# A change to a kernel

A Trainium2 kernel in raw Bass. Each change is traced through the code before it is run; then its result is given, and at the end why.

## The inputs

From the reference program:

~~~python
kernel_name = 'mk_prb_d1_jaxref_r4_42e5b3'
~~~

The reference program's inputs, by name, type and shape:

~~~text
L0_attn_x: float32 [8, 512, 256]
L0_attn_in_proj_w: float32 [512, 256]
L0_attn_in_proj_b: float32 [512]
L0_attn_conv_w: float32 [256, 1, 4]
L0_attn_conv_b: float32 [256]
L0_attn_bc_w: float32 [32, 256]
L0_attn_bc_b: float32 [32]
L0_attn_dt_w: float32 [256, 256]
L0_attn_dt_b: float32 [256]
L0_attn_A_log: float32 [256, 16]
L0_attn_D: float32 [256]
L0_attn_out_w: float32 [256, 256]
L0_attn_out_b: float32 [256]
L0_attn_ln_g: float32 [256]
L0_attn_ln_b: float32 [256]
L0_ffn_rw1: float32 [256, 256]
L0_ffn_rb1: float32 [256]
L0_ffn_rw2: float32 [256, 8]
L0_ffn_rb2: float32 [8]
L0_ffn_we1: float32 [8, 256, 1024]
L0_ffn_be1: float32 [8, 1024]
L0_ffn_we2: float32 [8, 1024, 256]
L0_ffn_be2: float32 [8, 256]
~~~

## The kernel

This version passes the check below. Parts that the changes do not touch are left out, as marked.

~~~python
from contextlib import ExitStack
import concourse.bass as bass
from concourse import mybir
from concourse.alu_op_type import AluOpType as ALU
ACT = mybir.ActivationFunctionType
AX = mybir.AxisListType
F32 = mybir.dt.float32
BF16 = mybir.dt.bfloat16
I32 = mybir.dt.int32
P = 128
B, L, D = 8, 512, 256
KD = D // P
NST, TAPS = 16, 4
E, H, TOPK = 8, 1024, 2
KH = H // P
TOK = B * L
TT = TOK // P
TB = L // P
EPS = 1e-5
MT = TOPK * TOK // P + E - 1
STEPS = 9
assert STEPS * B - 1 == MT
MC = MT + 3
PARTS = 96
BW = H + D
WBUF = 3
RING = 4
DECAYS = 4
REPS = 3
HBUF = 2
assert STEPS % WBUF == 0
C_INB, C_CW, C_CB, C_DTB, C_D, C_AL, C_RB1, C_BCB, NCOL = 0, 4, 12, 14, 16, 18, 50, 52, 53
NBC = 2 * NST
W_IN, W_BC, W_DT, W_OUT, NW = 0, 512, 544, 800, 1056
K_ID, K_IOTA, K_J, K_128, K_RST, K_TOK, K_PAD, NK = 0, 128, 256, 256 + MC, 288 + MC, 544 + MC, 576 + MC, 577 + MC
def held(eng, value):
    return value if isinstance(value, int) else eng.to_reg(value)
def build(nc, x, cols, rows, wmix, wroute, brows, we1, we2, consts, constb, out):
    ctx = ExitStack()
    with ctx:
        def sb(name, shape, dt=F32):
            return ctx.enter_context(nc.sbuf_tensor(name, shape, dt))
        def sem(name):
            return ctx.enter_context(nc.semaphore(name))
        psum = {n: ctx.enter_context(nc.psum_tensor("ps_" + n, [P, 512], F32))
                for n in ("up0", "up1", "yx", "fr")}
        u = ctx.enter_context(nc.psum_tensor("ps_u", [P, KD, L], F32))
        psum["before"], psum["totals"] = u[:, 0, :], u[:, 1, :]
        drive = ctx.enter_context(nc.psum_tensor("ps_drive", [P, KD, L], F32))
        psum["tr0"], psum["tr1"] = drive[:, 0, :], drive[:, 1, :]
        xn_d = nc.dram_tensor("xn_scratch", [TOK, D], F32, kind="Internal").ap()
        bc_d = nc.dram_tensor("bc_scratch", [B * NST, 2 * L], F32, kind="Internal").ap()
        xnt_d = nc.dram_tensor("xnt_scratch", [B * P, KD * L], F32, kind="Internal").ap()
# ... lines 54 to 68 left out
        mv = sb("mv", [P, TB, 2])
        rstd = sb("rstd", [P, TB])
# ... lines 71 to 75 left out
        gs, dtt = gd[:, 0, :, :], gd[:, 1, :, :]
# ... lines 77 to 82 left out
        rep = sb("rep", [P, REPS, 2, L])
        kbuf = rep[:, 0, :, :].rearrange("p r l -> p (r l)")
        th = rep[:, 1, :, :].rearrange("p r l -> p (r l)")
        ht = sb("ht", [P, HBUF, KH, P])
        bup = bpart[:, 0:H].rearrange("p (e c) -> p e c", c=P)
        yo = sb("yo", [P, D])
        rt_i = sb("rt_i", [P, TB], I32)
        scrap = sb("scrap", [P, 4])
        rt_t = sb("rt_t", [P, TB])
        RSQ = 12
        def rsqrt_part(dve, n, res, var, ti, tf, done, c):
            if n > 0:
                dve.wait_ge(done, c + n)
            if n == 0:
                dve.tensor_scalar(var, var, EPS, None, ALU.add).then_inc(done, 1)
            elif n == 1:
                dve.tensor_single_scalar(ti, var.bitcast(I32), 1, ALU.logical_shift_right).then_inc(done, 1)
            elif n == 2:
                dve.tensor_scalar(res.bitcast(I32), ti, -1.0, float(0x5F3759DF), ALU.mult, ALU.add).then_inc(done, 1)
            elif n % 3 == 0:
                dve.tensor_tensor(tf, res, res, ALU.mult).then_inc(done, 1)
            elif n % 3 == 1:
                dve.scalar_tensor_tensor(tf, tf, -0.5, var, ALU.mult, ALU.mult).then_inc(done, 1)
            else:
                dve.scalar_tensor_tensor(res, tf, 1.5, res, ALU.add, ALU.mult).then_inc(done, 1)
        def rsqrt(dve, res, var, ti, tf, done, c):
            for n in range(RSQ):
                rsqrt_part(dve, n, res, var, ti, tf, done, c)
            dve.wait_ge(done, c + RSQ)
        s_const = sem("s_const")
        s_w = sem("s_w")
        s_w1 = [sem(f"s_w1_{q}") for q in range(WBUF)]
        def flat(a):
            return a.rearrange("p k l -> p (k l)")
# ... lines 117 to 139 left out
        XP = 4
# ... lines 141 to 169 left out
                def store(h, q):
                    sync.wait_ge(s_xn, h * 8 + 4 * q + 4)
                    sync.dma_start(xn_v[h * 2 + q], xnb[q]).then_inc(s_xn_stored[q], 16)
                    sync.wait_ge(s_xt_copied, h * 4 + 2 * q + 2)
                    sync.dma_start(xnt_v[h * 2 + q], xtb[q]).then_inc(s_xt_stored[q], 16)
# ... lines 175 to 193 left out
                def statistics(n):
                    if n % 2 == 0:
                        dve.wait_ge(s_x[n // 2], 16)
                    for t in range(n * TB, n * TB + TB):
                        dve.bn_stats(stat1[:, t, :], xall[:, t, :]).then_inc(s_stats, 1)
                    dve.wait_ge(s_stats, n * TB + TB)
                    for t in range(n * TB, n * TB + TB):
                        dve.bn_aggr(mv1[:, t, :], stat1[:, t, :]).then_inc(s_meanvar, 1)
                def invert(piece):
                    at = slice(piece * 2 * TB, (piece + 1) * 2 * TB)
                    dve.wait_ge(s_meanvar, (piece + 1) * 2 * TB)
                    rsqrt(dve, rstd1[:, at], mv1[:, at, 1], ti1[:, at], tf1[:, at], s_rsqrt, piece * RSQ)
                def norm(h, q):
                    if h > 0:
                        dve.wait_ge(s_xn_stored[q], h * 16)
                        dve.wait_ge(s_turned, (h * 2 + q) * 2 - 2)
                        dve.wait_ge(s_residual, h * 2 + q - 1)
                    for j in range(TB):
                        t = (h * 2 + q) * TB + j
                        dve.tensor_scalar(xnb[q][:, j, :], xall[:, t, :], mv1[:, t, 0:1], rstd1[:, t:t + 1],
                                          ALU.subtract, ALU.mult).then_inc(s_xn, 1)
# ... lines 215 to 232 left out
                def turn(h, q):
                    pe.wait_ge(s_xn, h * 8 + 4 * q + 4)
                    pe.wait_ge(s_xt_copied, h * 4 + 2 * q)
                    for k in range(KD):
                        ps = psum[f"up{k}"]
                        for j in range(TB):
                            mm = pe.transpose(ps[:, j * P:(j + 1) * P], xnb[q][:, j, k * P:(k + 1) * P], ident[:, :])
                        mm.then_inc(s_turned, 1)
                def route(h, q):
                    pe.wait_ge(s_xt_copied, h * 4 + 2 * q + 2)
                    pe.wait_ge(s_route_hidden, h * 4 + 2 * q)
                    for m in range(KD):
                        for k in range(KD):
                            mm = pe.matmul(psum[f"tr{m}"][:, :], wr[:, k, m * P:(m + 1) * P], xtb[q][:, k, :],
                                           start=(k == 0), stop=(k == KD - 1))
                        mm.then_inc(s_route_mm, 1)
                def logits(h, q):
                    pe.wait_ge(s_route_hidden, h * 4 + 2 * q + 2)
                    pe.wait_ge(s_logits, h * 2 + q + 1)
                    for j in range(TB):
                        for k in range(KD):
                            mm = pe.matmul(psum["yx"][:, j * E:(j + 1) * E], rv[q][:, k, j * P:(j + 1) * P],
                                           wr[:, k, 256:264], start=(k == 0), stop=(k == KD - 1))
                    mm.then_inc(s_logits_mm, 1)
# ... lines 257 to 281 left out
                def copy_xt(h, q):
                    act.wait_ge(s_xt_stored[q], h * 16)
                    for k in range(KD):
                        act.wait_ge(s_turned, h * 4 + 2 * q + k + 1)
                        act.activation(xtb[q][:, k, :], psum[f"up{k}"][:, :], ACT.Copy).then_inc(s_xt_copied, 1)
                def hidden(h, q):
                    for m in range(KD):
                        act.wait_ge(s_route_mm, h * 4 + 2 * q + m + 1)
                        act.activation(rv[q][:, m, :], psum[f"tr{m}"][:, :], ACT.Silu,
                                       bias=col[:, C_RB1 + m:C_RB1 + m + 1]).then_inc(s_route_hidden, 1)
                def copy_logits(h, q):
                    act.wait_ge(s_logits_mm, h * 2 + q + 1)
                    act.activation(logit[:, bass.ts(h * 2 + q, TB), :],
                                   psum["yx"][:, 0:TB * E].rearrange("p (j e) -> p j e", e=E),
                                   ACT.Copy).then_inc(s_logits, 1)
# ... lines 297 to 319 left out
        KT = TOPK * TT
# ... lines 321 to 326 left out
        CH = 8
        NCH = KT // CH
# ... lines 329 to 344 left out
        s_sum = sem("s_sum")
        s_scanned = sem("s_scanned")
        s_a = sem("s_a")
        s_pad = sem("s_pad")
        s_xnt = sem("s_xnt")
        s_xtok = sem("s_xtok")
        s_fr_ready = sem("s_fr_ready")
        s_fr_read = sem("s_fr_read")
        s_tap0 = sem("s_tap0")
        s_taps = sem("s_taps")
        s_ln_shift = sem("s_ln_shift")
        s_conv = sem("s_conv")
        s_bc_stored = sem("s_bc_stored")
        s_rep = [sem(f"s_rep{q}") for q in range(REPS)]
        s_softplus = sem("s_softplus")
        s_dt = sem("s_dt")
        s_dtx = sem("s_dtx")
        s_y_start = sem("s_y_start")
        s_y_gated = sem("s_y_gated")
        s_times_b = sem("s_times_b")
# ... lines 365 to 367 left out
        s_ln_meanvar = sem("s_ln_meanvar")
        s_ln_rsqrt = sem("s_ln_rsqrt")
# ... lines 370 to 380 left out
        CT = KD * (TAPS - 1)
        IN = 8
        NU = NST // IN
# ... lines 384 to 394 left out
        front = {use: n for n, use in enumerate(uses)}
        def positive(n):
            return not isinstance(n, int) or n > 0
        with nc.Block() as block:
            @block.sync
            def _(sync):
                def load_xnt(b):
                    sync.wait_ge(s_fr_ready, front["gate", b - 1, 1] + 1)
                    sync.dma_start(xnt, xnt_v[b]).then_inc(s_xnt, 16)
                def load_xtok(b):
                    sync.wait_ge(s_out_rows, (b + B) * 16)
                    sync.dma_start(xtok[:, :, :], xn_v[b]).then_inc(s_xtok, 16)
# ... lines 407 to 415 left out
                def load_w1(b, i):
                    j, q = b * STEPS + i, i % WBUF
                    e = sync.value_load(te_i[0:1, bass.ds(j, 1)], min_val=0, max_val=E - 1)
                    if positive(b) or i >= WBUF:
                        sync.wait_ge(s_up_ready, j * 2 - 2 * WBUF + 2)
                    sync.dma_start(w1s[:, q, :, :],
                                   we1[bass.ds(e, 1)].rearrange("o (k p) h -> p (o k) h", p=P)).then_inc(s_w1[q], 16)
                def store_bc(b):
                    sync.wait_ge(s_fr_read, front["bc", b, 0] + 1)
                    sync.dma_start(bc_d.rearrange("(b n) (r l) -> b (n r) l", n=NST, r=2)[b], bcs[:, :]).then_inc(s_bc_stored, 16)
                def load_rep(g):
                    if g >= REPS:
                        sync.wait_ge(s_times_c, g - REPS + 1)
                    sync.wait_ge(s_bc_stored, (g // NST + 1) * 16)
                    sync.dma_start(rep[:, g % REPS, :, :].rearrange("p r l -> p (r l)"),
                                   bc_d[g].partition_broadcast(P)).then_inc(s_rep[g % REPS], 16)
# ... lines 432 to 453 left out
            def _(pool):
                def gather(j):
                    pool.wait_ge(s_tables, 2)
                    if j > 0:
                        pool.wait_ge(s_x_turned, j)
                    pool.indirect_dma_start(xg[:, :], None, xn_d[:, :],
                                            bass.IndirectOffsetOnAxis(ap=gid[:, j:j + 1], axis=0)).then_inc(s_gathered, 16)
                def scatter(s, b, i):
                    if s > 0:
                        pool.wait_ge(s_scattered, s * 16)
                    if i == 5:
                        pool.wait_ge(s_out_rows, (b + B) * 16)
                    pool.wait_ge(s_weighed, s + 1)
                    pool.indirect_dma_start(out[:, :], bass.IndirectOffsetOnAxis(ap=sid[:, s:s + 1], axis=0), yo[:, :], None,
                                            bounds_check=TOK - 1, oob_is_err=False,
                                            compute_op=ALU.add).then_inc(s_scattered, 16)
                def add_state(b, i, r):
                    g = b * NST + i * NU + r
                    if i == 0 and r == 0:
                        pool.wait_ge(s_y_start, (b + 1) * KD)
                    if positive(g):
                        pool.wait_ge(s_sum, g)
                    pool.wait_ge(s_times_c, g + 1)
                    pool.tensor_tensor(y[:, :, :], y[:, :, :], ring[:, g % RING, :, :],
                                       ALU.add).then_inc(s_sum, 1)
                def finish(b):
                    pool.wait_ge(s_ln_normed, (b + 1) * TB)
                    pool.tensor_tensor(xtok[:, :, :], xtok[:, :, :],
                                       gam[:, :].unsqueeze(1).to_broadcast([P, TB, D]), ALU.mult).then_inc(s_ln_scaled, 1)
                def add_out(b, tiles, scaled):
                    pool.wait_ge(s_scattered, tiles * 16)
                    pool.wait_ge(s_ln_scaled, scaled)
                    pool.dma_start(out_v[b], xtok[:, :, :], accum_op=ALU.add).then_inc(s_out_rows, 16)
                def step(b, i, prev=None, last=False):
                    s = b * STEPS + i
                    if i < IN:
                        add_state(b, i, 0)
                    if not (last and i >= STEPS - 4):
                        gather(s + 3)
                    if not (last and i == STEPS - 1):
                        scatter(s, b, i)
                    if i < IN and not (last and i == IN - 1):
                        add_state(b, i, 1)
                    if i == 4 and prev is not None:
                        finish(prev)
                        add_out(prev, s + 1, prev + 1)
                pool.wait_ge(s_bias_in, 48)
                pool.wait_ge(s_const_rows, 48)
                n = [0]
                def link(ins):
                    n[0] += 1
                    ins.then_inc(s_bias_step, 1)
                    pool.wait_ge(s_bias_step, n[0])
# ... lines 507 to 517 left out
                def weights_in(i, q, first=False):
# ... lines 519 to 523 left out
                    if q == 1:
                        pool.tensor_tensor(ov[q][:, :, 0, :], oa[q],
                                           idv[:, bass.ts(i * 2 + q, CH)].unsqueeze(2).to_broadcast([P, CH, MC]),
                                           ALU.mult).then_inc(s_ids_in[1], 1)
                    pool.tensor_tensor(ov[q][:, :, 1, :], oa[q],
                                       wv[:, bass.ts(i * 2 + q, CH)].unsqueeze(2).to_broadcast([P, CH, MC]),
                                       ALU.mult).then_inc(s_weights_in, 1)
                weights_in(0, 0, True)
                weights_in(0, 1, True)
# ... lines 533 to 542 left out
                add_out(B - 1, MT, B - 1 + TB)
                pool.wait_ge(s_gathered, 16 * MT)
                pool.wait_ge(s_scattered, 16 * MT)
                pool.wait_ge(s_out_rows, 16 * 2 * B)
            @block.scalar
            def _(act):
                act.activation(aneg, aneg, ACT.Exp).then_inc(s_a, 1)
                def conv_in(b, m, f):
                    act.wait_ge(s_fr_ready, f + 1)
                    if positive(b):
                        act.wait_ge(s_dt, b)
                    act.activation(xsv[:, m, :], psum["fr"][:, :], ACT.Identity,
                                   bias=col[:, C_INB + m:C_INB + m + 1]).then_inc(s_fr_read, 1)
                    if positive(b):
                        act.wait_ge(s_dtx, b)
                    else:
                        act.wait_ge(s_pad, 1)
                    act.wait_ge(s_fr_read, f + 1)
                    w = C_CW + TAPS * m
                    act.activation(xc[:, m, :], xs[:, m, 0:L], ACT.Identity, scale=col[:, w:w + 1],
                                   bias=col[:, C_CB + m:C_CB + m + 1]).then_inc(s_tap0, 1)
                def gate_in(b, m, f):
                    if positive(b) and m == 0:
                        act.wait_ge(s_y_gated, b)
                    act.wait_ge(s_fr_ready, f + 1)
                    act.activation(gs[:, m, :], psum["fr"][:, :], ACT.Silu,
                                   bias=col[:, C_INB + KD + m:C_INB + KD + m + 1]).then_inc(s_fr_read, 1)
                def conv_act(b):
                    act.wait_ge(s_taps, (b + 1) * CT)
                    for m in range(KD):
                        act.activation(xc[:, m, :], xc[:, m, :], ACT.Silu).then_inc(s_conv, 1)
                def bc_in(b, f):
                    act.wait_ge(s_fr_ready, f + 1)
                    if b > 0:
                        act.wait_ge(s_bc_stored, b * 16)
                    act.activation(bcs[:, :], psum["fr"][0:NBC, :], ACT.Identity,
                                   bias=col[0:NBC, C_BCB:C_BCB + 1]).then_inc(s_fr_read, 1)
                def dt_in(b, m, f):
                    act.wait_ge(s_fr_ready, f + 1)
                    if m == 0 and b > 0:
                        act.wait_ge(s_dt, b)
                    elif m == 0:
                        act.wait_ge(s_link, 1)
                        act.wait_ge(s_bias_step, 3)
                    act.activation(sp[:, m, :], psum["fr"][:, :], ACT.Abs,
                                   bias=col[:, C_DTB + m:C_DTB + m + 1]).then_inc(s_softplus, 1)
                    act.activation(xsv[:, m, :], psum["fr"][:, :], ACT.Identity,
                                   bias=col[:, C_DTB + m:C_DTB + m + 1]).then_inc(s_fr_read, 1)
                def exp_dt(b):
                    act.wait_ge(s_softplus, b * 4 + 2)
                    act.activation(sp[:, :, :], sp[:, :, :], ACT.Exp, scale=-1.0).then_inc(s_softplus, 1)
                def ln_dt(b):
                    act.wait_ge(s_softplus, b * 4 + 3)
                    act.activation(sp[:, :, :], sp[:, :, :], ACT.Ln, bias=1.0).then_inc(s_softplus, 1)
                def start_sum(b):
                    if b > 0:
                        act.wait_ge(s_fr_ready, front["out", b - 1, 1] + 1)
                    else:
                        act.wait_ge(s_tables, 2)
                    act.wait_ge(s_conv, (b + 1) * KD)
                    for m in range(KD):
                        act.activation(y[:, m, :], xc[:, m, :], ACT.Copy, scale=col[:, C_D + m:C_D + m + 1]).then_inc(s_y_start, 1)
                def decay(b, i, r):
                    g = b * NST + i * NU + r
                    if i == 0 and r == 0:
                        act.wait_ge(s_dt, b + 1)
                    act.wait_ge(s_scanned, g + 1)
                    for k in range(KD):
                        n = i * NU + r
                        act.activation(da[:, g % DECAYS, k, 1:], dtt[:, k, 1:], ACT.Exp,
                                       scale=aneg[:, k, n:n + 1]).then_inc(s_decay, 1)
                def copy_x(j):
                    act.wait_ge(s_x_turned, j + 1)
                    if positive(j):
                        act.wait_ge(s_up_ready, j * 2)
                    act.activation(xgt[:, :, :], tr_x.rearrange("p (k c) -> p k c", k=KD), ACT.Copy).then_inc(s_x_copied, 1)
                tables = [0]
                def table_of(func):
                    n = tables[0]
                    if n >= 4:
                        act.wait_ge(s_table, n - 3)
                    act.activation(scrap[:, n % 4:n % 4 + 1], col[:, 0:1], func).then_inc(s_table, 1)
                    tables[0] += 1
                def hidden(j, h):
                    act.wait_ge(s_up_ready, j * 2 + h + 1)
                    if h == 0 and j >= HBUF:
                        act.wait_ge(s_down_ready, j - HBUF + 1)
                    act.activation(ht[:, j % HBUF, 4 * h:4 * h + 4, :],
                                   psum[f"up{h}"][:, :].rearrange("p (k c) -> p k c", c=P),
                                   ACT.Silu).then_inc(s_hidden, 1)
                def weigh(j):
                    act.wait_ge(s_down_ready, j + 1)
                    if positive(j):
                        act.wait_ge(s_scattered, j * 16)
                    act.activation(yo[:, :], yx_y, ACT.Copy, scale=wslot[:, bass.ds(j, 1)]).then_inc(s_weighed, 1)
                def normalise(b):
                    act.wait_ge(s_ln_shift, b + 1)
                    for j in range(TB):
                        act.activation(xtok[:, j, :], xtok[:, j, :], ACT.Identity, scale=rstd[:, j:j + 1],
                                       bias=rt_t[:, j:j + 1]).then_inc(s_ln_normed, 1)
                def step(b, i):
                    s = b * STEPS + i
                    prepare = b < B - 1
                    if i + 1 < IN:
                        decay(b, i + 1, 0)
                    if i == 8 and prepare:
                        ln_dt(b + 1)
                    if s + 1 < MT:
                        table_of(ACT.Silu)
                        for h in range(2):
                            hidden(s + 1, h)
                    if i in (0, 1):
                        gate_in(b, i, front["gate", b, i])
                    if i == 0 and b > 0:
                        start_sum(b)
                    if i in (2, 3) and prepare:
                        conv_in(b + 1, i - 2, front["in", b + 1, i - 2])
                    if i == 4 and prepare:
                        conv_act(b + 1)
                    if i == 5 and prepare:
                        bc_in(b + 1, front["bc", b + 1, 0])
                    if i in (6, 7) and prepare:
                        dt_in(b + 1, i - 6, front["dt", b + 1, i - 6])
                    table_of(ACT.Exp)
                    if i + 1 < IN:
                        decay(b, i + 1, 1)
                    if i == 8 and prepare:
                        for r in range(NU):
                            decay(b + 1, 0, r)
                    if s + 2 < MT:
                        copy_x(s + 2)
                    if s < MT:
                        weigh(s)
                    if i == 3 and b > 0:
                        normalise(b - 1)
                    if i == 7 and prepare:
                        exp_dt(b + 1)
                conv_in(0, 0, 0)
                conv_in(0, 1, 1)
                act.wait_ge(s_diff, 1)
                act.activation(e2[:, 0:TT], l01[:, 0:TT], ACT.Exp).then_inc(s_exp2, 1)
                conv_act(0)
                bc_in(0, 2)
                dt_in(0, 0, 3)
                dt_in(0, 1, 4)
# ... lines 688 to 702 left out
            def _(dve):
                dve.memset(xs[:, :, 0:TAPS - 1], 0.0).then_inc(s_pad, 1)
                dve.wait_ge(s_a, 1)
                dve.tensor_scalar(aneg, aneg, -1.0, None, ALU.mult).then_inc(s_a, 1)
                dve.wait_ge(s_pad, 1)
                def tap(b, m, t):
                    if t == 1:
                        dve.wait_ge(s_tap0, b * KD + m + 1)
                    else:
                        dve.wait_ge(s_taps, b * CT + (TAPS - 1) * m + t - 1)
                    w = C_CW + TAPS * m + t
                    dve.scalar_tensor_tensor(xc[:, m, :], xs[:, m, t:t + L], col[:, w:w + 1], xc[:, m, :],
                                             ALU.mult, ALU.add).then_inc(s_taps, 1)
                def inputs(b):
                    if positive(b):
                        dve.wait_ge(s_decay, b * NST * KD)
                    dve.wait_ge(s_softplus, b * 4 + 4)
                    dve.scalar_tensor_tensor(dtt[:, :, :], xsv, 0.0, sp[:, :, :], ALU.max, ALU.add).then_inc(s_dt, 1)
                    dve.wait_ge(s_dt, b + 1)
                    dve.wait_ge(s_conv, (b + 1) * KD)
                    dve.tensor_tensor(u[:, :, :], xc, dtt[:, :, :], ALU.mult).then_inc(s_dtx, 1)
                def times_b(g):
                    if g % NST == 0:
                        dve.wait_ge(s_dtx, g // NST + 1)
                    dve.wait_ge(s_rep[g % REPS], (g // REPS + 1) * 16)
                    if g > 0:
                        dve.wait_ge(s_times_c, g)
                    dve.tensor_tensor(drive[:, :, :], u[:, :, :],
                                      rep[:, g % REPS, 0:1, :].to_broadcast([P, KD, L]), ALU.mult).then_inc(s_times_b, 1)
                def scan(g):
                    dve.wait_ge(s_times_b, g + 1)
                    dve.wait_ge(s_decay, g * 2 + 2)
                    states = drive[:, :, :].rearrange("p k l -> p (k l)")
                    dve.tensor_tensor_scan(states, da[:, g % DECAYS, :, :].rearrange("p k l -> p (k l)"), states, 0.0,
                                           ALU.mult, ALU.add).then_inc(s_scanned, 1)
                def times_c(g):
                    dve.wait_ge(s_scanned, g + DECAYS + 1)
                    if g >= RING:
                        dve.wait_ge(s_sum, g - RING + 1)
                    dve.tensor_tensor(ring[:, g % RING, :, :], drive[:, :, :],
                                      rep[:, g % REPS, 1:2, :].to_broadcast([P, KD, L]), ALU.mult).then_inc(s_times_c, 1)
                def gated(b):
                    dve.wait_ge(s_sum, (b + 1) * NST)
                    dve.wait_ge(s_fr_read, front["gate", b, 1] + 1)
                    dve.tensor_tensor(y[:, :, :], y[:, :, :], gs[:, :, :], ALU.mult).then_inc(s_y_gated, 1)
                def add_xn(b, half):
                    if half == 0:
                        dve.wait_ge(s_xtok, b * 16 + 16)
                    dve.wait_ge(s_fr_ready, front["out", b, half] + 1)
                    two = xtok[:, 2 * half:2 * half + 2, :]
                    dve.tensor_tensor(two, two, psum["fr"][:, :].rearrange("p (j d) -> p j d", j=2), ALU.add).then_inc(s_fr_read, 1)
                def statistics(b, j):
                    if j % 2 == 0:
                        dve.wait_ge(s_fr_read, front["out", b, j // 2] + 1)
                    dve.bn_stats(stat[:, j, :], xtok[:, j, :]).then_inc(s_ln_stats, 1)
                def mean_var(b):
                    counted = held(dve, b * TB + TB)
                    dve.wait_ge(s_a, 2)
                    dve.wait_ge(s_ln_stats, counted)
                    for j in range(TB):
                        dve.bn_aggr(mv[:, j, :], stat[:, j, :]).then_inc(s_ln_meanvar, 1)
                def invert(b, n):
                    if n == 0:
                        dve.wait_ge(s_ln_meanvar, b * TB + TB)
                    rsqrt_part(dve, n, rstd[:, :], mv[:, :, 1], rt_i[:, :], rt_t[:, :], s_ln_rsqrt, b * RSQ)
                def shift(b):
                    dve.wait_ge(s_ln_rsqrt, (b + 1) * RSQ)
                    dve.scalar_tensor_tensor(rt_t[:, :], mv[:, :, 0], -1.0, rstd[:, :], ALU.mult,
                                             ALU.mult).then_inc(s_ln_shift, 1)
                def between(b, i, k):
                    last = b - 1
                    if i == 0 and k == 0 and last >= 0:
                        gated(last)
                    if i == 0 and k == 4 and last >= 0:
                        add_xn(last, 0)
                    if i == 0 and k == 7 and last >= 0:
                        add_xn(last, 1)
                    if i == 1 and k in (4, 5, 6, 7) and last >= 0:
                        statistics(last, k - 4)
                    if i == 2 and k == 0 and last >= 0:
                        mean_var(last)
                    if i == 2 and last >= 0:
                        for n in range(RSQ // 8 * k + min(k, RSQ % 8), RSQ // 8 * (k + 1) + min(k + 1, RSQ % 8)):
                            invert(last, n)
                    if i == 3 and k == 0 and last >= 0:
                        shift(last)
                    if i in (2, 3) and k >= 5 and b < B - 1:
                        tap(b + 1, i - 2, k - 4)
                def step(b, i):
                    for r in range(NU):
                        g = b * NST + i * NU + r
                        times_b(g)
                        between(b, i, 4 * r)
                        scan(g)
                        between(b, i, 4 * r + 1)
                        times_c(g)
                        between(b, i, 4 * r + 2)
                        between(b, i, 4 * r + 3)
                steps = [0]
                def link(ins):
                    steps[0] += 1
                    ins.then_inc(s_link, 1)
                    dve.wait_ge(s_link, steps[0])
# ... lines 806 to 850 left out
                link(dve.tensor_tensor(slot, slot, psum["before"][:, 0:256].rearrange("p (e t) -> p e t", e=E), ALU.add))
# ... lines 852 to 865 left out
                link(dve.reciprocal(wv[:, 0:TT], l01[:, TT:2 * TT]))
                dve.tensor_tensor(wv[:, TT:2 * TT], e2[:, 0:TT], wv[:, 0:TT], ALU.mult).then_inc(s_values, 1)
                def one_hot(i, q, first=False):
                    if not first:
# ... lines 870 to 879 left out
                    if q == 0:
                        dve.wait_ge(s_tile_onehot, i * 2 + 1)
                        dve.tensor_tensor(ov[q][:, :, 0, :], oa[q],
                                          idv[:, bass.ts(i * 2, CH)].unsqueeze(2).to_broadcast([P, CH, MC]),
                                          ALU.mult).then_inc(s_ids_in[0], 1)
                for q in range(2):
                    dve.wait_ge(s_xn_stored[q], 16 * B // 2)
# ... lines 887 to 899 left out
                dve.tensor_copy(wslot[:, :], psum["up0"][:, MC:2 * MC]).then_inc(s_tables, 1)
                dve.tensor_scalar(gid[:, :], ids, k_pad, float(TOK - 1), ALU.add, ALU.min).then_inc(s_tables, 1)
                for r in range(DECAYS):
                    dve.memset(da[:, r, :, 0], 0.0).then_inc(s_scanned, 1)
                for b in range(B):
                    inputs(b)
                    for i in range(IN):
                        step(b, i)
                dve.wait_ge(s_times_c, B * NST)
                dve.wait_ge(s_sum, B * NST - 1)
                dve.tensor_tensor(y[:, :, :], y[:, :, :], ring[:, (B * NST - 1) % RING, :, :], ALU.add).then_inc(s_sum, 1)
                gated(B - 1)
                for half in range(2):
                    add_xn(B - 1, half)
                    for j in range(2):
                        statistics(B - 1, 2 * half + j)
                mean_var(B - 1)
                for n in range(RSQ):
                    invert(B - 1, n)
                dve.wait_ge(s_ln_rsqrt, B * RSQ)
                for j in range(TB):
                    dve.tensor_scalar(xtok[:, j, :], xtok[:, j, :], mv[:, j, 0:1], rstd[:, j:j + 1],
                                      ALU.subtract, ALU.mult).then_inc(s_ln_normed, 1)
                for j in range(TB):
                    dve.wait_ge(s_ln_normed, (B - 1) * TB + j + 1)
                    dve.tensor_tensor(xtok[:, j, :], xtok[:, j, :], gam[:, :], ALU.mult).then_inc(s_ln_scaled, 1)
            @block.tensor
            def _(pe):
                def project(at, rows_out, f, src):
                    if positive(f):
                        pe.wait_ge(s_fr_read, f)
                    for k in range(KD):
                        mm = pe.matmul(psum["fr"][0:rows_out, :], wm[:, k, at:at + rows_out], src[:, k, :],
                                       start=(k == 0), stop=(k == KD - 1))
                    mm.then_inc(s_fr_ready, 1)
                def proj_in(b, m, f):
                    if m == 0:
                        pe.wait_ge(s_xnt, b * 16 + 16)
                    project(W_IN + m * P, P, f, xnt)
                def proj_bc(b, f):
                    pe.wait_ge(s_conv, b * KD + KD)
                    project(W_BC, NBC, f, xc)
                def proj_dt(m, f):
                    project(W_DT + m * P, P, f, xc)
                def proj_out(b, half):
                    pe.wait_ge(s_y_gated, b + 1)
                    pe.wait_ge(s_fr_read, front["out", b, half])
                    for c in range(2):
                        j = 2 * half + c
                        dst = psum["fr"][:, c * D:(c + 1) * D]
                        pe.matmul(dst, sel[:, E:E + 1].to_broadcast([PARTS, P]), bpart[:, H:BW],
                                  start=True, stop=False)
                        for k in range(KD):
                            mm = pe.matmul(dst, y[:, k, j * P:(j + 1) * P], wm[:, k, W_OUT:W_OUT + D],
                                           start=False, stop=(k == KD - 1))
                    mm.then_inc(s_fr_ready, 1)
                def turn_x(j):
                    pe.wait_ge(s_gathered, j * 16 + 16)
                    if positive(j):
                        pe.wait_ge(s_hidden, j * 2 - 1)
                    for k in range(KD):
                        mm = pe.transpose(tr_x[:, k * P:(k + 1) * P], xg[:, k * P:(k + 1) * P], ident[:, :])
                    mm.then_inc(s_x_turned, 1)
                def expert(j):
                    return pe.value_load(te_i[0:1, bass.ds(j, 1)], min_val=0, max_val=E - 1)
                def up(b, i, e, h):
                    j, q = b * STEPS + i, i % WBUF
                    if h == 0:
                        pe.wait_ge(s_x_copied, j + 1)
                        pe.wait_ge(s_w1[q], b * (16 * STEPS // WBUF) + 16 * (i // WBUF) + 16)
                    if positive(j):
                        pe.wait_ge(s_hidden, j * 2 - 1 + h)
                    bank = psum[f"up{h}"]
                    pe.matmul(bank[:, :], bup[:, bass.ds(e, 1), :],
                              sel[:, 4 * h:4 * h + 4].unsqueeze(2).to_broadcast([PARTS, 4, P]),
                              start=True, stop=False)
                    for c in range(4):
                        at = (4 * h + c) * P
                        for k in range(KD):
                            mm = pe.matmul(bank[:, c * P:(c + 1) * P], w1s[:, q, k, at:at + P], xgt[:, k, :],
                                           start=False, stop=(c == 3 and k == KD - 1))
                    mm.then_inc(s_up_ready, 1)
                def down(j, e, half):
                    if half == 0:
                        if positive(j):
                            pe.wait_ge(s_weighed, j)
                        else:
                            pe.wait_ge(s_w, 16 * E)
                        pe.matmul(yx_y, sel[:, bass.ds(e, 1)].to_broadcast([PARTS, P]), bpart[:, H:BW],
                                  start=True, stop=False)
                    pe.wait_ge(s_hidden, j * 2 + half + 1)
                    for k in range(half * KH // 2, (half + 1) * KH // 2):
                        mm = pe.matmul(yx_y, ht[:, j % HBUF, k, :], w2[:, bass.ds(e, 1), k, :], start=False, stop=(k == KH - 1))
                    if half == 1:
                        mm.then_inc(s_down_ready, 1)
                def step(b, i, e, e_next):
                    s = b * STEPS + i
                    prepare = b < B - 1
                    if s + 1 < MT:
                        up(b, i + 1, e_next, 0)
                    if i == 0 and b > 0:
                        proj_out(b - 1, 1)
                    if i == 1:
                        proj_in(b, KD + 1, front["gate", b, 1])
                    if i in (2, 3) and prepare:
                        proj_in(b + 1, i - 2, front["in", b + 1, i - 2])
                    if i == 5 and prepare:
                        proj_bc(b + 1, front["bc", b + 1, 0])
                    if i in (6, 7) and prepare:
                        proj_dt(i - 6, front["dt", b + 1, i - 6])
                    if s + 1 < MT:
                        up(b, i + 1, e_next, 1)
                    e_after = expert(s + 2) if s + 2 < MT else None
                    if i == 0:
                        proj_in(b, KD, front["gate", b, 0])
                    if s < MT:
                        down(s, e, 0)
                        if s + 2 < MT:
                            turn_x(s + 2)
                        down(s, e, 1)
                    if i == 8:
                        proj_out(b, 0)
                    return e_next, e_after
                pe.wait_ge(s_wmix, 16)
                proj_in(0, 0, 0)
# ... lines 1025 to 1027 left out
                pe.matmul(psum["totals"][:, 0:256], ones, both, start=True, stop=True).then_inc(s_counts, 1)
                def place(i, q, a, first, last):
                    return pe.matmul(psum["up0"][:, 0:2 * MC], ob[q][:, a, :],
                                     ov[q][:, a, :, :].rearrange("p v c -> p (v c)"), start=first, stop=last)
                def chunk(i, q, first, last):
                    pe.wait_ge(s_pos_onehot, i * 2 + q + 1)
                    pe.wait_ge(s_ids_in[q], i + 1)
                    pe.wait_ge(s_weights_in, i * 2 + q + 1)
                    for a in range(CH):
                        mm = place(i, q, a, first and a == 0, last and a == CH - 1)
                    mm.then_inc(s_placed, 1)
# ... lines 1039 to 1061 left out
_ORDER = ("x", "cols", "rows", "wmix", "wroute", "brows", "we1", "we2", "consts", "constb")
def kernel(**inputs):
# ... lines 1064 to 1068 left out
    def by_part(v):
        return v.reshape(-1, P).T
    def rows_of(w):
        return w.reshape(KD, P, -1).transpose(1, 0, 2)
# ... lines 1073 to 1096 left out
        np.eye(P, dtype=np.float32), one * p, one * np.arange(MC, dtype=np.float32),
# ... lines 1098 to 1103 left out
    for name in _ORDER:
        v = np.ascontiguousarray(lay[name])
        arrays[f"in_{name}"] = v
        args.append(nc.dram_tensor(f"in_{name}", v.shape, mybir.dt.from_np(v.dtype), kind="ExternalInput").ap())
    res = nc.dram_tensor("out_0", (TOK, D), F32, kind="ExternalOutput").ap()
# ... lines 1109 to 1112 left out
~~~

## The check

Each version is built for the chip and then run in the instruction-level simulator with its race detector on. The run must end, and the outputs must be finite and agree with the reference within bounds. A version can fail by a data race, a semaphore race, a deadlock, NaN or inf, wrong values, a read of memory that it has not written, or a refusal by the build. The simulator fills memory that was never written with NaN and refuses most reads of bytes that still belong to an earlier tile.

## Change 1, to the kernel above

~~~diff
--- before.py
+++ after.py
@@ -89,6 +89,7 @@
         rt_i = sb("rt_i", [P, TB], I32)
         scrap = sb("scrap", [P, 4])
         rt_t = sb("rt_t", [P, TB])
+        rt_l = sb("rt_l", [P, TB])
         RSQ = 12
         def rsqrt_part(dve, n, res, var, ti, tf, done, c):
             if n > 0:
@@ -352,7 +353,10 @@
         s_fr_read = sem("s_fr_read")
         s_tap0 = sem("s_tap0")
         s_taps = sem("s_taps")
-        s_ln_shift = sem("s_ln_shift")
+        s_ln_eps = sem("s_ln_eps")
+        s_ln_log = sem("s_ln_log")
+        s_ln_seed = sem("s_ln_seed")
+        s_ln_newton = sem("s_ln_newton")
         s_conv = sem("s_conv")
         s_bc_stored = sem("s_bc_stored")
         s_rep = [sem(f"s_rep{q}") for q in range(REPS)]
@@ -476,6 +480,28 @@
                     pool.wait_ge(s_times_c, g + 1)
                     pool.tensor_tensor(y[:, :, :], y[:, :, :], ring[:, g % RING, :, :],
                                        ALU.add).then_inc(s_sum, 1)
+                def gated(b):
+                    pool.wait_ge(s_sum, (b + 1) * NST)
+                    pool.wait_ge(s_fr_read, front["gate", b, 1] + 1)
+                    pool.tensor_tensor(y[:, :, :], y[:, :, :], gs[:, :, :], ALU.mult).then_inc(s_y_gated, 1)
+                def add_eps(b):
+                    var = mv[:, :, 1]
+                    pool.wait_ge(s_ln_meanvar, (b + 1) * TB)
+                    pool.tensor_scalar(var, var, EPS, None, ALU.add).then_inc(s_ln_eps, 1)
+                def newton(b):
+                    pool.wait_ge(s_ln_seed, b + 1)
+                    pool.wait_ge(s_ln_eps, b + 1)
+                    pool.tensor_tensor(rt_t[:, :], rstd[:, :], rstd[:, :], ALU.mult).then_inc(s_ln_newton, 1)
+                    pool.wait_ge(s_ln_newton, b * 6 + 1)
+                    pool.tensor_tensor(rt_t[:, :], rt_t[:, :], mv[:, :, 1], ALU.mult).then_inc(s_ln_newton, 1)
+                    pool.wait_ge(s_ln_newton, b * 6 + 2)
+                    pool.tensor_scalar(rt_t[:, :], rt_t[:, :], -0.5, 1.5, ALU.mult, ALU.add).then_inc(s_ln_newton, 1)
+                    pool.wait_ge(s_ln_newton, b * 6 + 3)
+                    pool.tensor_tensor(rstd[:, :], rt_t[:, :], rstd[:, :], ALU.mult).then_inc(s_ln_newton, 1)
+                    pool.wait_ge(s_ln_newton, b * 6 + 4)
+                    pool.tensor_tensor(rt_t[:, :], mv[:, :, 0], rstd[:, :], ALU.mult).then_inc(s_ln_newton, 1)
+                    pool.wait_ge(s_ln_newton, b * 6 + 5)
+                    pool.tensor_scalar(rt_t[:, :], rt_t[:, :], -1.0, None, ALU.mult).then_inc(s_ln_newton, 1)
                 def finish(b):
                     pool.wait_ge(s_ln_normed, (b + 1) * TB)
                     pool.tensor_tensor(xtok[:, :, :], xtok[:, :, :],
@@ -494,6 +520,12 @@
                         scatter(s, b, i)
                     if i < IN and not (last and i == IN - 1):
                         add_state(b, i, 1)
+                    if i == IN - 1 and not last:
+                        gated(b)
+                    if i == 2 and prev is not None:
+                        add_eps(prev)
+                    if i == 3 and prev is not None:
+                        newton(prev)
                     if i == 4 and prev is not None:
                         finish(prev)
                         add_out(prev, s + 1, prev + 1)
@@ -635,8 +667,14 @@
                     if positive(j):
                         act.wait_ge(s_scattered, j * 16)
                     act.activation(yo[:, :], yx_y, ACT.Copy, scale=wslot[:, bass.ds(j, 1)]).then_inc(s_weighed, 1)
+                def seed_root(b):
+                    act.wait_ge(s_ln_eps, b + 1)
+                    act.activation(rt_l[:, :], mv[:, :, 1], ACT.Ln).then_inc(s_ln_log, 1)
+                def seed_exp(b):
+                    act.wait_ge(s_ln_log, b + 1)
+                    act.activation(rstd[:, :], rt_l[:, :], ACT.Exp, scale=-0.5).then_inc(s_ln_seed, 1)
                 def normalise(b):
-                    act.wait_ge(s_ln_shift, b + 1)
+                    act.wait_ge(s_ln_newton, b * 6 + 6)
                     for j in range(TB):
                         act.activation(xtok[:, j, :], xtok[:, j, :], ACT.Identity, scale=rstd[:, j:j + 1],
                                        bias=rt_t[:, j:j + 1]).then_inc(s_ln_normed, 1)
@@ -645,7 +683,7 @@
                     prepare = b < B - 1
                     if i + 1 < IN:
                         decay(b, i + 1, 0)
-                    if i == 8 and prepare:
+                    if i == 7 and prepare:
                         ln_dt(b + 1)
                     if s + 1 < MT:
                         table_of(ACT.Silu)
@@ -661,21 +699,26 @@
                         conv_act(b + 1)
                     if i == 5 and prepare:
                         bc_in(b + 1, front["bc", b + 1, 0])
-                    if i in (6, 7) and prepare:
-                        dt_in(b + 1, i - 6, front["dt", b + 1, i - 6])
+                        dt_in(b + 1, 0, front["dt", b + 1, 0])
+                    if i == 6 and prepare:
+                        dt_in(b + 1, 1, front["dt", b + 1, 1])
+                    if i == 2 and b > 0:
+                        seed_root(b - 1)
                     table_of(ACT.Exp)
+                    if i == 2 and b > 0:
+                        seed_exp(b - 1)
+                    if s + 2 < MT:
+                        copy_x(s + 2)
                     if i + 1 < IN:
                         decay(b, i + 1, 1)
                     if i == 8 and prepare:
                         for r in range(NU):
                             decay(b + 1, 0, r)
-                    if s + 2 < MT:
-                        copy_x(s + 2)
                     if s < MT:
                         weigh(s)
                     if i == 3 and b > 0:
                         normalise(b - 1)
-                    if i == 7 and prepare:
+                    if i == 6 and prepare:
                         exp_dt(b + 1)
                 conv_in(0, 0, 0)
                 conv_in(0, 1, 1)
@@ -758,34 +801,25 @@
                 def mean_var(b):
                     counted = held(dve, b * TB + TB)
                     dve.wait_ge(s_a, 2)
+                    if b > 0:
+                        dve.wait_ge(s_ln_newton, b * 6)
                     dve.wait_ge(s_ln_stats, counted)
                     for j in range(TB):
                         dve.bn_aggr(mv[:, j, :], stat[:, j, :]).then_inc(s_ln_meanvar, 1)
-                def invert(b, n):
+                def invert(n):
                     if n == 0:
-                        dve.wait_ge(s_ln_meanvar, b * TB + TB)
-                    rsqrt_part(dve, n, rstd[:, :], mv[:, :, 1], rt_i[:, :], rt_t[:, :], s_ln_rsqrt, b * RSQ)
-                def shift(b):
-                    dve.wait_ge(s_ln_rsqrt, (b + 1) * RSQ)
-                    dve.scalar_tensor_tensor(rt_t[:, :], mv[:, :, 0], -1.0, rstd[:, :], ALU.mult,
-                                             ALU.mult).then_inc(s_ln_shift, 1)
+                        dve.wait_ge(s_ln_meanvar, B * TB)
+                    rsqrt_part(dve, n, rstd[:, :], mv[:, :, 1], rt_i[:, :], rt_t[:, :], s_ln_rsqrt, 0)
                 def between(b, i, k):
                     last = b - 1
-                    if i == 0 and k == 0 and last >= 0:
-                        gated(last)
                     if i == 0 and k == 4 and last >= 0:
                         add_xn(last, 0)
                     if i == 0 and k == 7 and last >= 0:
                         add_xn(last, 1)
-                    if i == 1 and k in (4, 5, 6, 7) and last >= 0:
-                        statistics(last, k - 4)
-                    if i == 2 and k == 0 and last >= 0:
+                    if i == 1 and k in (2, 3, 6, 7) and last >= 0:
+                        statistics(last, (2, 3, 6, 7).index(k))
+                    if i == 1 and k == 7 and last >= 0:
                         mean_var(last)
-                    if i == 2 and last >= 0:
-                        for n in range(RSQ // 8 * k + min(k, RSQ % 8), RSQ // 8 * (k + 1) + min(k + 1, RSQ % 8)):
-                            invert(last, n)
-                    if i == 3 and k == 0 and last >= 0:
-                        shift(last)
                     if i in (2, 3) and k >= 5 and b < B - 1:
                         tap(b + 1, i - 2, k - 4)
                 def step(b, i):
@@ -915,8 +949,8 @@
                         statistics(B - 1, 2 * half + j)
                 mean_var(B - 1)
                 for n in range(RSQ):
-                    invert(B - 1, n)
-                dve.wait_ge(s_ln_rsqrt, B * RSQ)
+                    invert(n)
+                dve.wait_ge(s_ln_rsqrt, RSQ)
                 for j in range(TB):
                     dve.tensor_scalar(xtok[:, j, :], xtok[:, j, :], mv[:, j, 0:1], rstd[:, j:j + 1],
                                       ALU.subtract, ALU.mult).then_inc(s_ln_normed, 1)
@@ -1005,13 +1039,15 @@
                         proj_in(b + 1, i - 2, front["in", b + 1, i - 2])
                     if i == 5 and prepare:
                         proj_bc(b + 1, front["bc", b + 1, 0])
-                    if i in (6, 7) and prepare:
-                        proj_dt(i - 6, front["dt", b + 1, i - 6])
+                    if i == 6 and prepare:
+                        proj_dt(1, front["dt", b + 1, 1])
                     if s + 1 < MT:
                         up(b, i + 1, e_next, 1)
                     e_after = expert(s + 2) if s + 2 < MT else None
                     if i == 0:
                         proj_in(b, KD, front["gate", b, 0])
+                    if i == 5 and prepare:
+                        proj_dt(0, front["dt", b + 1, 0])
                     if s < MT:
                         down(s, e, 0)
                         if s + 2 < MT:
~~~

### Trace

1. Hunks in order.
 - `rt_l`: new [128,4] fp32 SBUF tensor, 16 bytes per partition.
 - Semaphores: `s_ln_shift` leaves; `s_ln_eps`, `s_ln_log`, `s_ln_seed`, `s_ln_newton` come in.
 - Pool gains `gated` (y, gs), `add_eps` (mv), `newton` (rt_t, rstd, mv).
 - Pool `step`: `gated(b)` at i == 7, `add_eps(prev)` at i == 2, `newton(prev)` at i == 3, all after `scatter` and `add_state(b, i, 1)`.
 - ACT gains `seed_root` (mv to rt_l) and `seed_exp` (rt_l to rstd); `normalise` waits on `s_ln_newton`.
 - ACT `step`: `ln_dt` to i == 7, `dt_in` to i == 5 and 6, `exp_dt` to i == 6, seeds at i == 2, `copy_x` ahead of the second `decay`.
 - DVE: `mean_var` gets a wait and moves to i == 1, k == 7; `statistics` moves; `gated(last)`, per-block `invert` and `shift` leave; the tail uses `s_ln_rsqrt` from 0.
 - PE: `proj_dt(0)` moves to step 5 after the second `up`, `proj_dt(1)` to step 6.

2. Operands. The eight PSUM banks are taken by up0, up1, yx, fr, u (two) and drive (two). So y, gs, mv, rstd, rt_t and rt_l lie in SBUF, and Pool may use them; the Trainium skill's PSUM page bars GpSimd only from PSUM. `rt_l` is written by the `Ln` and read by the `Exp` after `s_ln_log`. Space growth is 16 bytes.

3. The fr bank order. Does the moved projection break the slot count? PE issues bc then dt0 in step 5 and dt1 in step 6; `front` keeps bc, dt0, dt1 in the same relative order. `proj_dt(0)` waits for `s_fr_read` from `bc_in`. ACT reaches `bc_in` in step 5 after both `hidden(s + 1, h)`, which need `up(..., 0)` and `up(..., 1)`; both come before `proj_dt(0)` on PE. No cycle arises. `proj_dt(1)` needs `dt_in(b + 1, 0)`, in ACT step 5. That closes.

4. Softplus counts for b+1 = 1: `dt_in` gives 5 and 6, `exp_dt(1)` waits 1*4+2 = 6, gives 7; `ln_dt(1)` at step 7 waits 7, gives 8; `inputs(1)` waits 8. `dt_in(1, 0)` waits s_dt >= 1, so sp and xsv have been read by `inputs(0)`. `conv_act(1)` at step 4 waits for all taps, so the xs readers have ended too. Counts agree.

5. `copy_x(s + 2)` before `decay(b, i + 1, 1)`. Is there a cycle with DVE? The copy needs `turn_x(s + 2)`, which needs `gather(s + 2)` in Pool step s-1, and that needs `s_times_c` for step i-1, r = 0. Its decay was issued in ACT step s-2. `down(s, 0)` needs `weigh(s - 1)`, already issued. None needs the later decay.

6. Pool `gated(b)`. After `add_state(b, 7, 1)` s_sum can reach 16(b+1); the wait `s_sum, (b + 1) * NST` covers it. gs is covered by `front["gate", b, 1] + 1`. `proj_out(b, 0)` in PE step 8 waits `s_y_gated, b + 1`, and DVE keeps its own `gated` for B-1. The decays for step 7 are issued in ACT step 6, so Pool can get there.

7. LayerNorm buffers. `newton(b)` overwrites rt_t; the readers in `normalise(b - 1)` ended before Pool's `finish(b - 1)`, which waits on `s_ln_normed`. `mean_var(b)` waits `s_ln_newton, b * 6`, after the previous reads of mv: `seed_root` had to finish before `seed_exp`, and `newton` waited on the seed. The removed `shift` is replaced by the fifth and sixth newton instructions. Values: t = rstd², times var, 1.5 - 0.5t, times rstd is the usual step. No stale value seen.

8. The new chain between Pool and ACT. What must ACT have done before Pool reaches `add_eps(prev)`? The Pool stream of step(1, 2), s = 11, is:
 - `add_state(1, 2, 0)`;
 - `gather(14)`, waiting s_x_turned >= 14;
 - `scatter(11, 1, 2)`, with `pool.wait_ge(s_weighed, s + 1)`, i.e. s_weighed >= 12;
 - `add_state(1, 2, 1)`;
 - `add_eps(0)`, giving the first `s_ln_eps`.
 The Pool calls of `step` are left out, but `prev` must be b-1: `finish(prev)` at i == 4 pairs with `normalise(b - 1)` at ACT i == 3, and y of block b is not complete by step 4 of b.

9. The ACT stream of step(1, 2), s = 11: `decay(1, 3, 0)`, `table_of(Silu)`, two `hidden(12, h)`, `conv_in(2, 0, ...)`, then `seed_root(0)` with `act.wait_ge(s_ln_eps, b + 1)`, i.e. >= 1. Only after that come `table_of(Exp)`, `seed_exp(0)`, `copy_x(13)`, `decay(1, 3, 1)` and `weigh(11)`.

10. Can anything else raise s_weighed to 12? The sole increment is in `weigh(j)`, one per j; `weigh(0)` to `weigh(10)` give 11. Pool's scatter therefore needs `weigh(11)`. Can anything else raise `s_ln_eps`? Only `add_eps`, and its first call stands behind that scatter in the same Pool stream. A wait holds up all that follows in its stream. So ACT waits for Pool's `add_eps(0)`, and Pool waits for ACT's `weigh(11)`.

11. Pool is also held one instruction earlier. `gather(14)` waits s_x_turned >= 14, which is `turn_x(13)` in PE step 11. That needs `hidden(12, 0)`, issued by ACT before `seed_root`, so the gather goes through and the cycle shuts exactly at the scatter. DVE then stops for want of `decay(1, 3, 1)` (g = 23), and PE for want of `weigh(11)`.

12. Do the neighbouring chains share this? `newton(0)` would sit in Pool step 3 after `scatter(12)`, and `normalise(0)` comes after `weigh(12)` in ACT step 3, so that pair is ordered soundly. Only the seed at i == 2 stands on the wrong side of `weigh`.

13. Weighing. No race, space or value fault came out of the other hunks. The cycle of steps 8 to 10 depends on program order in two streams and no timing, and it is met in block 1, step 2, on every schedule. The forecast is a deadlock between `seed_root(0)` on ACT and `scatter(11)` on Pool.

Verdict before the run: it deadlocks (chance of passing: 3 in 100).

### Result

The version deadlocked.

~~~text
DeadlockException: Deadlock detected!
simulate(): machine quiescent with 11 timeline(s) still parked — deadlock:
  Core 0: ACT waits for PL, PL waits for ACT.
  Core 0: ACT is stuck at I-3865 (Activation, kernel.py:672): s_ln_eps (Sem155) is 0 and must be >= 1. PL I-2465 (TensorScalarPtr, kernel.py:490) would add 1, but comes 5 instructions after I-2459, where PL is stuck; 6 more instructions would add to it.
  Core 0: PL is stuck at I-2459 (RegisterMove, just before kernel.py:471): s_weighed (Sem184) is 11 and must be >= 12. ACT I-3878 (Activation, kernel.py:669) would add 1, but comes 9 instructions after I-3865, where ACT is stuck; 59 more instructions would add to it.
  Core 0: SP is stuck at I-1013 (EventSemaphore, just before kernel.py:434): s_times_c (Sem171) is 23 and must be >= 24. DVE I-5808 (TensorTensor, kernel.py:785) would add 1, but comes 3 instructions after I-5803, where DVE is stuck; 104 more instructions would add to it.
  Core 0: DVE is stuck at I-5803 (TensorScalarPtr, kernel.py:779): 
~~~

## Trying a fix

Steps 8 to 10 found this: ACT's wait for `s_ln_eps` (0, needs 1) is `seed_root(0)`; Pool's for `s_weighed` (11, needs 12) is `scatter(11)`. The repair must put `add_eps` ahead of that scatter, so that both seeds stay around `table_of(ACT.Exp)` as the change placed them.

~~~diff
--- before.py
+++ after.py
@@ -517,4 +517,6 @@
                     if not (last and i >= STEPS - 4):
                         gather(s + 3)
+                    if i == 2 and prev is not None:
+                        add_eps(prev)
                     if not (last and i == STEPS - 1):
                         scatter(s, b, i)
@@ -523,6 +525,4 @@
                     if i == IN - 1 and not last:
                         gated(b)
-                    if i == 2 and prev is not None:
-                        add_eps(prev)
                     if i == 3 and prev is not None:
                         newton(prev)
~~~

`add_eps(0)` now waits only for `mean_var(0)`, which DVE issues before `times_c(20)`, and stands behind `gather(14)`, whose `hidden(12, 0)` precedes `seed_root(0)`. ACT can then reach `weigh(11)`. Counts, operands and space stay the same, and `newton` still waits for both seed and epsilon. The remaining risk is a race or a wrong count in later blocks that the deadlock hid, chiefly around the left-out Pool calls. Chance of passing: 86 in 100.

The patched version passed the check.

The pass confirms that the early `add_eps` opens the cycle; the patched version was not run on a chip. It cures the fault. The scatter at `i == 2` now also stands behind `add_eps`, whose wait for the previous block's statistics is already met once `add_state(b, 2, 0)` has passed. "must put `add_eps` ahead of that scatter" is too strong: issuing `weigh(s)` ahead of the seeds in ACT step 2 would open the cycle too, a place no run tested.

## Why change 1 failed

The rule comes from the code: a wait holds all later instructions of its stream, so no timing can open a cycle between two streams.

Before the change ACT's `normalise` waited on DVE alone, through `s_ln_shift`, and the printed DVE block code never waits for `s_weighed`. DVE did wait for Pool through `s_sum`, but `times_c(21)`, the last one before `shift(0)`, asks only for `s_sum` >= 18, which Pool's `add_state(1, 0, 1)` gives two steps before `scatter(11)`. Of the LayerNorm's own arithmetic Pool had only the multiply in `finish`, after `normalise`.

A chip would hang too (not run): the same waits sit in the same streams, and the Trainium skill's page on debugging hangs lists unsatisfiable semaphore waits as a usual cause.

The trace in hindsight. The forecast before the first run was right, and steps 8 to 10 decided it.

Step 11 is false in one clause: it has PE stop "for want of `weigh(11)`". PE step 12 begins with `up` for j = 13, which waits for `s_x_copied` >= 14. `copy_x(13)` gives that and stands on ACT behind `seed_root(0)`. PE stops there, before `down(12, e, 0)` asks for `s_weighed` >= 12.

Step 8 rested on left-out Pool calls of `step` for `prev`; the message confirms that `add_eps` comes after the stuck scatter. The pass of the patched version bears out that the other hunks hid no second fault that the check finds.

To carry over. When work is split between engines that wait for each other, place each new wait in program order on every stream involved. Check that the awaited increment does not stand, directly or through other engines, behind a wait for something that the waiting engine issues only after its own wait.
